# A change to a kernel

A Trainium2 kernel in raw Bass. Each change is traced through the code before it is run; then its result is given, and at the end why.

## The inputs

From the reference program:

~~~python
kernel_name = 'mk_hybrid_d1_jaxref_r8_ef65d2'
~~~

The reference program's inputs, by name, type and shape:

~~~text
L0_attn_a_x: float32 [4, 512, 128]
L0_attn_a_w_qkv: float32 [128, 384]
L0_attn_a_b_qkv: float32 [384]
L0_attn_a_w_proj: float32 [128, 128]
L0_attn_a_b_proj: float32 [128]
L0_attn_b_Wq: float32 [128, 128]
L0_attn_b_bq: float32 [128]
L0_attn_b_Wd: float32 [128, 32]
L0_attn_b_bd: float32 [32]
L0_attn_b_Wu: float32 [32, 256]
L0_attn_b_bu: float32 [256]
L0_attn_b_Wo: float32 [128, 128]
L0_attn_b_bo: float32 [128]
L0_ffn_wqkv: float32 [2, 128, 1536]
L0_ffn_q_scale: float32 [2, 64]
L0_ffn_k_scale: float32 [2, 64]
L0_ffn_wo: float32 [2, 512, 128]
L0_ffn_ln_g: float32 [2, 128]
L0_ffn_ln_b: float32 [2, 128]
L0_ffn_w1: float32 [2, 128, 682]
L0_ffn_b1: float32 [2, 682]
L0_ffn_w2: float32 [2, 341, 128]
L0_ffn_b2: float32 [2, 128]
~~~

## The kernel

This version passes the check below. Parts that the changes do not touch are left out, as marked.

~~~python
from contextlib import ExitStack
import numpy as np
import concourse.bass as bass
from concourse import mybir
F32 = mybir.dt.float32
F32R = mybir.dt.float32r
BF16 = mybir.dt.bfloat16
ACT = mybir.ActivationFunctionType
ALU = mybir.AluOpType
AX_X = mybir.AxisListType.X
P = 128
T = 512
SEQS = 4
CALLS = 2
BANKS = 8
HA, DA = 16, 8
HW, DW, WIN = 8, 64, 64
PAIRS = HW // 2
TILES = T // P
LAYERS = 2
QK_SCALE = 8.0
HID = 341
HID_BLOCKS = [(0, 128), (128, 128), (256, HID - 256)]
MASKED = -1e30
LN_EPS = 1e-5
EXP_AND_LN, SQRT, GELU = "natural_log_exp_and_others", "sqrt_and_others", "gelu_and_others"
ROPE = TILES * 2 * DW
_WIDTHS = [("ident", P), ("center", P), ("block8", P + HA), ("ones", P), ("select", 4 * P), ("minus", 1),
           ("cos", ROPE), ("sin", ROPE)]
CONST = {}
# ... lines 31 to 34 left out
CONST_COLS = _at
TABLES = CONST["cos"][0]
KEPT = CONST["select"][0]
CONSTB = {"ident": (0, P), "mask_first": (P, 2 * P), "mask": (2 * P, 3 * P)}
CONSTB_COLS = 3 * P
def constants():
    c = np.zeros((P, CONST_COLS), np.float32)
    def col(name):
        a, b = CONST[name]
        return c[:, a:b]
    r = np.arange(P)
    col("ident")[:] = np.eye(P)
    quad, lane = r % 32, r[:, None] % 32
# ... lines 48 to 76 left out
class Phase:
    def __init__(self, nc, label):
        self.nc, self.label, self.held, self.ctx = nc, label, {}, ExitStack()
    def __call__(self, name):
        if name not in self.held:
            self.held[name] = self.ctx.enter_context(self.nc.semaphore(f"{self.label}_{name}"))
        return self.held[name]
    def close(self):
        numbers = sorted(x.num for x in self.held.values())
        start = 0
        for i in range(1, len(numbers) + 1):
            if i == len(numbers) or numbers[i] != numbers[i - 1] + 1:
                self.nc.gpsimd.sem_clear(range(numbers[start], numbers[i - 1] + 1))
                start = i
        self.nc.all_engine_barrier(sem_only=True)
        self.ctx.close()
def build(nc, a, out):
    with ExitStack() as top:
        def sb(name, shape, dt=F32, ctx=top):
            return ctx.enter_context(nc.sbuf_tensor(name, shape, dt))
        g = Kept()
        g.x_d = a["L0_attn_a_x"]
        g.psum = top.enter_context(nc.psum_tensor("psum", [P, BANKS, T], F32))
# ... lines 100 to 120 left out
        g.w0_l = sb("w0_l", [P, 3 * T], F32R)
        def cst(name, lo=0, n=None):
            s, e = CONST[name]
            return const[:, s + lo:e if n is None else s + lo + n]
        def cstb(name, lo=0, n=None):
            s, e = CONSTB[name]
            return constb[:, s + lo:e if n is None else s + lo + n]
        g.cst, g.cstb, g.ident = cst, cstb, cst("ident")
        def wqkv_of(layer):
            return a["L0_ffn_wqkv"][layer:layer + 1].rearrange("a p n -> (a p) n")
        def column(v):
            return v.rearrange("(p c) -> p c", c=1)
        def scales_tables_and_weights_b():
# ... lines 134 to 141 left out
                      (g.wu_b[32:33, P:2 * P].rearrange("r (h d) -> r h d", d=DA), bu[1]),
                      (g.wo_b[:, :], a["L0_attn_b_Wo"]), (g.bo_b[:, :], column(a["L0_attn_b_bo"]))]
            for layer in range(LAYERS):
                for i, name in enumerate(("L0_ffn_q_scale", "L0_ffn_k_scale")):
                    v = a[name][layer:layer + 1]
                    at = DW * i
                    pieces.append((g.qks[:, 0, layer, at:at + DW], v.to_broadcast([P, DW])))
                    for half in range(2):
                        dst, src = at + 32 * half, 32 * (1 - half)
                        pieces.append((g.qks[:, 1, layer, dst:dst + 32], v[:, src:src + 32].to_broadcast([P, 32])))
            return pieces
        g.wqkv_of, g.scales_tables_and_weights_b, g.column = wqkv_of, scales_tables_and_weights_b, column
        with ExitStack() as early:
            g.tables = sb("tables", [P, 2 * ROPE], ctx=early)
            g.qks = sb("qks", [P, 2, LAYERS, 2 * DW], ctx=early)
            attention_a(nc, a, g)
        stream(nc, a, g, out)
SHIFTED = [(slice(0, 64), slice(0, T), slice(0, T)), (slice(64, P), slice(1, T), slice(0, T - 1))]
QUADS = HA // 4
SLOTS = 8 * QUADS
E_LAG = 14
ROWS_T = 3 * DA
ROWS_E = ROWS_T + 1
VCOLS = 12
AROUND = sorted([(-32, "turn_x", 0), (-31, "stats", 0), (-27, "turn_n", 0), (-21, "queries_keys", 0),
                 (-16, "stack", 0), (-5, "stack", 1), (2, "values", 0), (4, "stack", 2), (8, "stack", 3),
                 *((8 * quad + 9, "maxima", quad) for quad in range(QUADS)),
                 *((8 * quad + 22, "sums", quad) for quad in range(QUADS)),
                 *((8 * quad + 23, "sums_2", quad) for quad in range(QUADS)),
                 *((8 * quad + 26, "turn_sums", quad) for quad in range(QUADS)),
                 (51, "features", 0), (53, "project", 0), (56, "center_y", 0), (60, "var_y", 0)])
def slots_a():
    plan = []
    for slot in range(AROUND[0][0], SEQS * SLOTS + AROUND[-1][0] + 1):
        if 0 <= slot < SEQS * SLOTS:
            plan.append(("scores", slot))
        if 0 <= slot - E_LAG < SEQS * SLOTS:
            plan.append(("by_key", slot - E_LAG))
        for n in range(SEQS):
            for at, work, quad in AROUND:
                if SLOTS * n + at == slot:
                    plan.append((work, QUADS * n + quad if work in PER_QUAD else n))
    return plan
PER_QUAD = ("stack", "maxima", "sums", "sums_2", "turn_sums")
def attention_a(nc, a, g):
    psum, ident, X, Y = g.psum, g.ident, g.X, g.Y
    plan = slots_a()
    norms = [(work[-1], n) for work, n in plan if work[:6] == "center"]
    number = {x: i for i, x in enumerate(norms)}
    pairs = [x for x in plan if x[0] in ("scores", "by_key")]
    pair_at = {x: i for i, x in enumerate(pairs)}
    singles = []
    for work, i in plan:
        if work == "queries_keys":
            singles += [("q", i), ("k", i)]
        elif work == "stack":
            singles += [("q_stack", i), ("k_stack", i)]
        elif work[:6] == "center" or work[:3] == "var":
            singles += [(work[:-2], number[work[-1], i])]
        elif work not in ("scores", "by_key", "sums_2", "stats"):
            singles += [(work, i)]
    at = {x: i for i, x in enumerate(singles)}
    def pair(work, i):
        return slice(2 * (pair_at[work, i] % 3), 2 * (pair_at[work, i] % 3) + 2)
    def bank(work, i):
        return 6 + at[work, i] % 2
    FREED = {"scores": (("maxed", lambda i: i + 1),), "by_key": (("exped", lambda i: i + 1),),
             "turn_x": (("x_copied", lambda i: i + 1),), "turn_n": (("xc", lambda i: i + 1),),
             "center": (("ln_kept", lambda i: i + 1),),
             "var": (("ln_log", lambda i: i + 1),),
             "q": (("biased", lambda i: 2 * i + 1),), "k": (("biased", lambda i: 2 * i + 2),),
             "values": (("v_copied", lambda i: i + 1),),
             "q_stack": (("q_stacked", lambda i: i + 1),), "k_stack": (("k_stacked", lambda i: i + 1),),
             "maxima": (("row_made", lambda i: i + 1),), "sums": (("o_copied", lambda i: i + 1),),
             "turn_sums": (("divided", lambda i: i + 1),), "features": (("o_ready", lambda i: i + 1),),
             "project": (("x_added", lambda i: i + 1),)}
    def heads(slot):
        return slot // SLOTS, slot // 8, slot // 4 % 2, slot % 4
    with ExitStack() as ctx:
        def sb(name, shape, dt=F32):
            return ctx.enter_context(nc.sbuf_tensor(f"a_{name}", shape, dt))
        XT = sb("XT", [P, 2, 4, P])
        const = sb("const", [P, TABLES - KEPT])
        SELECT = sb("SELECT", [P, 4, P], F32R)
        ln_squared = sb("ln_squared", [P, T])
        CEN = sb("CEN", [P, 2, T])
        LR = sb("LR", [P, T])
        XN = sb("XN", [P, 4, P])
        STATS = sb("STATS", [P, 4, 6])
        MV = sb("MV", [P, 4, 2])
        RS = sb("RS", [P, 2, 4])
        XC = sb("XC", [P, T])
        QF = sb("QF", [P, 2, T])
        QH = sb("QH", [P, 2, T], F32R)
        QL = sb("QL", [P, 2, T], F32R)
        QS = sb("QS", [P, 2, QUADS, T], F32R)
        KS = sb("KS", [P, 2, QUADS, T], F32R)
        VA = sb("VA", [P, 2, 4, HA, VCOLS])
        M = sb("M", [P, 2, 4, 4])
        MROW = sb("MROW", [4, 2, T], F32R)
        PT = sb("PT", [P, 8, 4, T])
        OC = sb("OC", [P, 2, T])
        RD = sb("RD", [P, 2, 4, 4])
        OT = sb("OT", [P, 4, HA, DA])
        ON = sb("ON", [P, T])
        constb_f = ON[:, 0:CONSTB_COLS]
        s = Phase(nc, "a")
        def cst(name):
            lo, hi = CONST[name]
            return g.cst(name) if hi <= KEPT else const[:, lo - KEPT:hi - KEPT]
        block = nc.Block()
        with block:
            @block.sync
            def _(sp):
                def load(dst, src, sem):
                    sp.dma_start(dst, src).then_inc(s(sem), 16)
                def x_of(n):
                    return g.x_d[n:n + 1].rearrange("a (t p) d -> p (a t) d", p=P)
# ... lines 260 to 271 left out
                for work, i in plan:
                    if work == "turn_x" and i + 2 < SEQS:
                        sp.wait_ge(s("x_turned"), i + 1)
                        sp.wait_ge(s("centered" if i else "normed"), 1)
                        load(XT[:, i % 2, :, :], x_of(i + 2), f"x_loaded{i % 2}")
                    elif work == "maxima":
                        n, quad = i // QUADS, i % QUADS
                        sp.wait_ge(s("row_made"), i + 1)
# ... lines 280 to 285 left out
                        todo = todo[8:]
                assert not todo
                for name, n in (("tables", 1), ("const", 1), ("const_a", 1), ("wa", 1), ("bias_in", 5),
                                ("weights", len(pieces))):
                    sp.wait_ge(s(name), 16 * n)
            @block.gpsimd
            def _(pool):
                nc.gpsimd.memset(g.eps[:, :], LN_EPS).then_inc(s("eps"), 1)
                nc.gpsimd.memset(g.tiny[:, :], 1e-24).then_inc(s("eps"), 1)
                for b in range(2):
                    nc.gpsimd.memset(VA[:, b, :, :, :], 0.0).then_inc(s("v_zero"), 1)
                    pool.wait_ge(s("v_zero"), b + 1)
                    nc.gpsimd.memset(VA[:, b, :, :, DA:DA + 1], 1.0).then_inc(s("v_ones"), 1)
                pool.wait_ge(s("eps"), 2)
                def normalize(x, dst, sem):
                    pool.wait_ge(s("ln_kept"), x + 1)
                    pool.wait_ge(s("ln_recip"), x + 1)
                    nc.gpsimd.tensor_tensor(dst, CEN[:, x % 2, :], LR[:, :], ALU.mult).then_inc(s(sem), 1)
                for work, n in plan:
                    if work == "stats" and n:
                        pool.wait_ge(s("stats"), n + 1)
                        pool.wait_ge(s("n_turned"), n)
                        nc.gpsimd.tensor_tensor(XN[:, :, :], XT[:, n % 2, :, :],
# ... lines 309 to 312 left out
                        nc.gpsimd.tensor_tensor(XN[:, :, :], XN[:, :, :],
                                                RS[:, n % 2, :, None].to_broadcast([P, 4, P]), ALU.mult)\
                          .then_inc(s("normed"), 1)
                    elif work == "var_y":
                        normalize(number["y", n], Y[:, n, :], "y_new")
                    elif work == "queries_keys":
                        if n:
                            pool.wait_ge(s("k_stack"), QUADS * n)
                        for w in range(2):
                            pool.wait_ge(s("biased"), 2 * n + w + 1)
                            nc.gpsimd.tensor_copy(QH[:, w, :], QF[:, w, :]).then_inc(s("high"), 1)
                            pool.wait_ge(s("high"), 2 * n + w + 1)
                            nc.gpsimd.tensor_tensor(QL[:, w, :], QF[:, w, :], QH[:, w, :].bitcast(F32), ALU.subtract)\
                                .then_inc(s("low"), 1)
                    elif work == "project" and n == 2:
                        for i in range(3):
                            cols = slice(T * i, T * i + T)
                            pool.wait_ge(s("weights_high"), i + 1)
                            nc.gpsimd.tensor_tensor(g.w0_l[:, cols], g.raw[:, cols], g.w0_h[:, cols].bitcast(F32),
                                                    ALU.subtract).then_inc(s("weights_low"), 1)
                    elif work == "project" and n == 1:
                        pool.wait_ge(s("weights"), 16 * len(g.scales_tables_and_weights_b()))
                        for i, table in enumerate((g.cos, g.sin)):
                            for layer in range(LAYERS):
                                nc.gpsimd.tensor_tensor(
                                    table[:, layer, :, :, :].rearrange("p t w d -> p t (w d)"),
                                    g.tables[:, ROPE * i:ROPE * i + ROPE].rearrange("p (t x) -> p t x", t=TILES),
                                    g.qks[:, i, layer, None, :].to_broadcast([P, TILES, 2 * DW]), ALU.mult)\
                                  .then_inc(s("rope"), 1)
                pool.wait_ge(s("rope"), 2 * LAYERS)
                pool.wait_ge(s("weights_low"), 3)
                pool.wait_ge(s("y_new"), SEQS)
            @block.tensor
            def _(pe):
                def freed(work, i):
                    for name, value in FREED[work]:
                        pe.wait_ge(s(name), value(i))
                def take_pair(work, i):
                    x = pair_at[work, i]
                    if x >= 3:
                        freed(*pairs[x - 3])
                    return psum[:, pair(work, i), :]
                def take(work, i):
                    x = at[work, i]
                    if x >= 2:
                        freed(*singles[x - 2])
                    return psum[:, bank(work, i), :]
                def weighted_sums(i, tiles):
                    n, quad = i // QUADS, i % QUADS
                    dst = psum[:, bank("sums", i), :]
                    for kt in tiles:
                        pe.wait_ge(s("exped"), 8 * i + 4 + kt + 1)
                        for j in range(4):
                            last = nc.tensor.matmul(dst[32 * j:32 * j + VCOLS, :], VA[:, n % 2, kt, 4 * quad + j, :],
                                                    PT[:, (4 * i + j) % 8, kt, :], start=(kt == 0), stop=(kt == 3))
                    return last
                pe.wait_ge(s("const"), 16)
                for work, i in plan:
                    if work == "turn_x":
                        pe.wait_ge(s(f"x_loaded{i % 2}"), 16 * (i // 2 + 1))
                        dst = take("turn_x", i)
                        for t in range(4):
                            last = nc.tensor.transpose(dst[:, P * t:P * t + P], XT[:, i % 2, t, :], ident)
                        last.then_inc(s("x_turned"), 1)
                    elif work == "turn_n":
                        pe.wait_ge(s("normed"), i + 1)
                        dst = take("turn_n", i)
                        for t in range(4):
                            last = nc.tensor.transpose(dst[:, P * t:P * t + P], XN[:, t, :], ident)
                        last.then_inc(s("n_turned"), 1)
                    elif work[:6] == "center":
                        pe.wait_ge(s("x_added"), i + 1)
                        x = number[work[-1], i]
                        nc.tensor.matmul(take("center", x), cst("center"), X[:, i, :], start=True, stop=True)\
                          .then_inc(s("center"), 1)
                    elif work[:3] == "var":
                        x = number[work[-1], i]
                        pe.wait_ge(s("ln_squared"), x + 1)
                        nc.tensor.matmul(take("var", x), cst("ones"), ln_squared[:, :], start=True, stop=True)\
                          .then_inc(s("var"), 1)
                    elif work == "queries_keys":
                        if i == 0:
                            pe.wait_ge(s("wa"), 16)
                        pe.wait_ge(s("xc"), i + 1)
                        for w, kind in enumerate("qk"):
                            nc.tensor.matmul(take(kind, i), g.wa[:, P * w:P * w + P], XC[:, :], start=True, stop=True)\
                              .then_inc(s("projected_qk"), 1)
                    elif work == "values":
                        dst = take("values", i)
                        for t in range(4):
                            last = nc.tensor.matmul(dst[:, P * t:P * t + P], XC[:, P * t:P * t + P],
                                                    g.wa[:, 2 * P:3 * P], start=True, stop=True)
                        last.then_inc(s("projected_v"), 1)
                    elif work == "stack":
                        n, quad = i // QUADS, i % QUADS
                        rows = slice(32 * quad, 32 * quad + 32)
                        if i == 0:
                            pe.wait_ge(s("select"), 1)
                            pe.wait_ge(s("const_a"), 16)
                        for w, kind in enumerate(("q_stack", "k_stack")):
                            pe.wait_ge(s("low"), 2 * n + w + 1)
                            dst = take(kind, i)
# ... lines 415 to 417 left out
                            last.then_inc(s(kind), 1)
                    elif work == "scores":
                        n, quads, j, t = heads(i)
                        if j == 0 and t == 0:
                            pe.wait_ge(s("q_stacked"), quads + 1)
                            pe.wait_ge(s("k_stacked"), quads + 1)
                        dst = take_pair("scores", i)
                        for h in range(2):
                            rows = slice(32 * (2 * j + h), 32 * (2 * j + h) + ROWS_T)
                            last = nc.tensor.matmul(dst[:, h, :], QS[rows, n % 2, quads % QUADS, P * t:P * t + P],
                                                    KS[rows, n % 2, quads % QUADS, :], start=True, stop=True)
                        last.then_inc(s("scored"), 1)
                    elif work == "by_key":
                        n, quads, j, t = heads(i)
                        if j == 0 and t == 0:
                            pe.wait_ge(s(f"row_in{quads % 2}"), 64 * (quads // 2 + 1))
                        dst = take_pair("by_key", i)
                        for h in range(2):
                            rows = slice(32 * (2 * j + h), 32 * (2 * j + h) + ROWS_E)
                            last = nc.tensor.matmul(dst[:, h, :], KS[rows, n % 2, quads % QUADS, P * t:P * t + P],
                                                    QS[rows, n % 2, quads % QUADS, :], start=True, stop=True)
                        last.then_inc(s("scored_by_key"), 1)
                    elif work == "maxima":
                        pe.wait_ge(s("maxed"), 8 * i + 8)
                        dst = take("maxima", i)
                        for t in range(4):
                            last = nc.tensor.transpose(dst[0:4, P * t:P * t + P], M[:, i % 2, t, :], ident)
                        last.then_inc(s("maxima"), 1)
                    elif work == "sums":
                        if i % QUADS == 0:
                            pe.wait_ge(s("v_copied"), i // QUADS + 1)
                        take("sums", i)
                        weighted_sums(i, (0, 1))
                    elif work == "sums_2":
                        weighted_sums(i, (2, 3)).then_inc(s("summed"), 1)
                    elif work == "turn_sums":
                        pe.wait_ge(s("o_copied"), i + 1)
                        dst = take("turn_sums", i)
                        for t in range(4):
                            last = nc.tensor.transpose(dst[:, P * t:P * t + P], OC[:, i % 2, P * t:P * t + P], ident)
                        last.then_inc(s("sums_turned"), 1)
                    elif work == "features":
                        pe.wait_ge(s("divided"), QUADS * (i + 1))
                        dst = take("features", i)
                        for t in range(4):
                            last = nc.tensor.transpose(dst[:, P * t:P * t + P],
                                                       OT[:, t, :, :].rearrange("p h d -> p (h d)"), ident)
                        last.then_inc(s("features"), 1)
                    elif work == "project":
                        if i == 0:
                            pe.wait_ge(s("bias_in"), 5 * 16)
                        pe.wait_ge(s("o_ready"), i + 1)
                        nc.tensor.matmul(take("project", i), g.wpa[:, :], ON[:, :], start=True, stop=True)\
                          .then_inc(s("project"), 1)
            @block.scalar
            def _(act):
                nc.scalar.preload_act_table_set(EXP_AND_LN)
                act.wait_ge(s("const_a"), 16)
                nc.scalar.activation(SELECT[:, :, :], cst("select").rearrange("p (i x) -> p i x", i=4), ACT.Copy)\
                  .then_inc(s("select"), 1)
                for work, i in plan:
                    if work == "turn_x":
                        act.wait_ge(s("x_turned"), i + 1)
                        nc.scalar.activation(X[:, i, :], psum[:, bank("turn_x", i), :], ACT.Copy)\
                          .then_inc(s("x_copied"), 1)
                    elif work == "stats":
                        if i == 0:
                            act.wait_ge(s("eps"), 2)
                        act.wait_ge(s("stats"), i + 1)
                        if i >= 2:
                            act.wait_ge(s("normed"), i - 1)
# ... lines 489 to 491 left out
                        nc.scalar.activation(RS[:, i % 2, :], RS[:, i % 2, :], ACT.Exp, scale=-0.5)\
                          .then_inc(s("rstd"), 1)
                    elif work == "turn_n":
                        act.wait_ge(s("n_turned"), i + 1)
                        if i:
                            act.wait_ge(s("projected_v"), i)
                        nc.scalar.activation(XC[:, :], psum[:, bank("turn_n", i), :], ACT.Copy).then_inc(s("xc"), 1)
                    elif work[:6] == "center":
                        x = number[work[-1], i]
# ... lines 501 to 505 left out
                    elif work[:3] == "var":
# ... lines 507 to 513 left out
                        nc.scalar.activation(LR[:, :], LR[:, :], ACT.Exp, scale=-0.5)\
                          .then_inc(s("ln_recip"), 1)
                    elif work == "queries_keys":
                        for w, kind in enumerate("qk"):
                            act.wait_ge(s("projected_qk"), 2 * i + w + 1)
                            if i:
                                act.wait_ge(s("low"), 2 * i - 1 + w)
                            nc.scalar.activation(QF[:, w, :], psum[:, bank(kind, i), :], ACT.Identity,
                                                 bias=g.bqk[:, w:w + 1]).then_inc(s("biased"), 1)
                    elif work == "values":
                        act.wait_ge(s("projected_v"), i + 1)
                        act.wait_ge(s("v_ones"), 2)
                        if i >= 2:
                            act.wait_ge(s("summed"), QUADS * (i - 1))
                        nc.scalar.activation(VA[:, i % 2, :, :, 0:DA],
                                             psum[:, bank("values", i), :].rearrange("p (t h d) -> p t h d", t=4, d=DA),
                                             ACT.Copy).then_inc(s("v_copied"), 1)
                    elif work == "stack":
                        n, quad = i // QUADS, i % QUADS
                        act.wait_ge(s("q_stack"), i + 1)
                        if n >= 2:
                            act.wait_ge(s("scored_by_key"), 8 * (i - 2 * QUADS) + 8)
                        nc.scalar.activation(QS[:, n % 2, quad, :], psum[:, bank("q_stack", i), :], ACT.Copy)\
                          .then_inc(s("q_stacked"), 1)
                    elif work == "maxima":
                        act.wait_ge(s("maxima"), i + 1)
                        if i >= 2:
                            act.wait_ge(s(f"row_in{i % 2}"), 64 * (i // 2))
                        nc.scalar.activation(MROW[:, i % 2, :], psum[0:4, bank("maxima", i), :], ACT.Copy)\
                          .then_inc(s("row_made"), 1)
                    elif work == "by_key":
                        n, quads, j, t = heads(i)
                        if j == 0 and t == 0 and quads >= 2:
                            act.wait_ge(s("summed"), quads - 1)
                        act.wait_ge(s("scored_by_key"), i + 1)
                        h = (4 * quads + 2 * j) % 8
                        nc.scalar.activation(PT[:, h:h + 2, t, :], psum[:, pair("by_key", i), :], ACT.Exp,
                                             scale=float(DA) ** -0.5).then_inc(s("exped"), 1)
                    elif work == "sums_2":
                        act.wait_ge(s("summed"), i + 1)
                        if i >= 2:
                            act.wait_ge(s("sums_turned"), i - 1)
                        nc.scalar.activation(OC[:, i % 2, :], psum[:, bank("sums", i), :], ACT.Copy)\
                          .then_inc(s("o_copied"), 1)
                    elif work == "project" and i == 2:
                        act.wait_ge(s("weights"), 16 * len(g.scales_tables_and_weights_b()))
                        for j in range(3):
                            cols = slice(T * j, T * j + T)
                            nc.scalar.activation(g.w0_h[:, cols], g.raw[:, cols], ACT.Copy)\
                              .then_inc(s("weights_high"), 1)
                    elif work == "features":
                        act.wait_ge(s("features"), i + 1)
                        if i:
                            act.wait_ge(s("project"), i)
                        else:
                            act.wait_ge(s("tables_cast"), 1)
                            act.wait_ge(s("bias_in"), 5 * 16)
                        nc.scalar.activation(ON[:, :], psum[:, bank("features", i), :], ACT.Identity,
                                             bias=g.bqk[:, 2:3]).then_inc(s("o_ready"), 1)
            @block.vector
            def _(dve):
                dve.wait_ge(s("const_a"), 16)
                dve.wait_ge(s("tables"), 16)
                nc.vector.tensor_copy(g.constb[:, :], constb_f).then_inc(s("tables_cast"), 1)
                dve.wait_ge(s("tables_cast"), 1)
                for work, i in plan:
                    if work == "stats":
                        dve.wait_ge(s(f"x_loaded{i % 2}"), 16 * (i // 2 + 1))
                        if i:
# ... lines 583 to 589 left out
                        for t in range(4):
                            last = nc.vector.bn_aggr(MV[:, t, :], STATS[:, t, :])
                        last.then_inc(s("stats"), 1)
                        if i == 0:
                            dve.wait_ge(s("rstd"), 1)
# ... lines 595 to 598 left out
                    elif work[:6] == "center":
# ... lines 600 to 603 left out
                        nc.vector.tensor_copy(CEN[:, x % 2, :], psum[:, bank("center", x), :]).then_inc(s("ln_kept"), 1)
                    elif work == "stack":
                        n, quad = i // QUADS, i % QUADS
                        dve.wait_ge(s("k_stack"), i + 1)
                        if n >= 2:
                            dve.wait_ge(s("scored_by_key"), 8 * (i - 2 * QUADS) + 8)
                        nc.vector.tensor_scalar(KS[:, n % 2, quad, :], psum[:, bank("k_stack", i), :], cst("minus"), None,
                                                ALU.add).then_inc(s("k_stacked"), 1)
                    elif work == "scores":
                        n, quads, j, t = heads(i)
                        if j == 0 and t == 0 and quads >= 2:
                            dve.wait_ge(s("maxima"), quads - 1)
                        dve.wait_ge(s("scored"), i + 1)
                        nc.vector.tensor_reduce(M[:, quads % 2, t, 2 * j:2 * j + 2], psum[:, pair("scores", i), :],
                                                AX_X, ALU.max).then_inc(s("maxed"), 1)
                    elif work == "turn_sums":
                        n, quad = i // QUADS, i % QUADS
                        dve.wait_ge(s("sums_turned"), i + 1)
                        x = psum[:, bank("turn_sums", i), :].rearrange("p (t j c) -> p t j c", t=4, c=32)
                        nc.vector.reciprocal(RD[:, i % 2, :, :], x[:, :, :, DA]).then_inc(s("den_recip"), 1)
                        dve.wait_ge(s("den_recip"), i + 1)
                        if n and quad == 0:
                            dve.wait_ge(s("features"), n)
                        nc.vector.tensor_tensor(OT[:, :, 4 * quad:4 * quad + 4, :], x[:, :, :, 0:DA],
                                                RD[:, i % 2, :, :, None].to_broadcast([P, 4, 4, DA]), ALU.mult)\
                          .then_inc(s("divided"), 1)
                    elif work == "project":
                        dve.wait_ge(s("project"), i + 1)
                        if i == 0:
                            dve.wait_ge(s("bias_in"), 5 * 16)
                        nc.vector.scalar_tensor_tensor(out=X[:, i, :], in0=psum[:, bank("project", i), :],
                                                       scalar=g.bpa[:, 0:1], in1=X[:, i, :], op0=ALU.add, op1=ALU.add)\
                          .then_inc(s("x_added"), 1)
        s.close()
GROUP_TILES = SEQS * TILES
GROUPS = CALLS * LAYERS * SEQS
TOTAL = GROUPS * TILES
def place(k):
    m = k // TILES
    return m // SEQS % LAYERS, m % SEQS, k % TILES
def last_layer(m):
    return m // SEQS % LAYERS == LAYERS - 1
def last_call(m):
    return m // (SEQS * LAYERS) == CALLS - 1
def of_tile(k):
    return k
def of_group(k):
    return k // TILES if k % TILES == TILES - 1 else None
def of_sequence(k):
    m = k // TILES
    return m % SEQS if k % TILES == TILES - 1 and last_layer(m) and not last_call(m) else None
def of_end(k):
    m = k // TILES
    return m % SEQS if k % TILES == TILES - 1 and last_layer(m) and last_call(m) else None
STEP = {
    "PE": [("latent", 8, of_sequence), ("features_b", 10, of_sequence),
           ("project", 0, of_tile), ("turn", 1, of_tile), ("context", 9, of_sequence), ("project_b", 10, of_sequence),
# ... lines 661 to 680 left out
def engine_plan(engine):
    plan = []
    for step in range(TOTAL + 8):
        for stage, lag, whose in STEP[engine]:
            k = step - lag
            if 0 <= k < TOTAL and whose(k) is not None:
                if stage == "lead" and not 1 <= k < SEQS or stage == "split" and k >= 3:
                    continue
                plan.append((stage, whose(k)))
    return plan
def number_norms():
    norms = [(stage[7:], i) for stage, i in engine_plan("PE") if stage[:7] == "center_"]
    return norms, {x: i for i, x in enumerate(norms)}
def stream(nc, a, g, out):
# ... lines 695 to 702 left out
        elif stage in ("scores", "sums", "keys_b", "tokens_b"):
            order += [(stage, 2 * i), (stage, 2 * i + 1)]
        elif stage in ("turn_p", "turn_p_2"):
# ... lines 706 to 714 left out
        elif stage in ("turn_o", "wo", "w2", "context", "features_b", "project_b", "store"):
            order += [(stage, i)]
    at = {x: i for i, x in enumerate(order)}
    def bank(kind, i):
        return at[kind, i] % BANKS
    FREED = {"q": ("sin_done", lambda i: 2 * i + 1), "k": ("sin_done", lambda i: 2 * i + 2),
# ... lines 721 to 731 left out
    def moved(k):
        return sum(16 if i % TILES == 0 else 32 for i in range(k % 4, k + 1, 4))
    def finals(m):
        return sum(last_layer(i) for i in range(m + 1))
    with ExitStack() as ctx:
        def sb(name, shape, dt=F32):
            return ctx.enter_context(nc.sbuf_tensor(f"f_{name}", shape, dt))
        HH = sb("HH", [P, SEQS, T], F32R)
        HL = sb("HL", [P, SEQS, T], F32R)
# ... lines 741 to 748 left out
        SQ = sb("SQ", [P, 2, T])
        SS = sb("SS", [P, 2, 2 * HW])
        LN = sb("LN", [P, 2, 2 * HW])
        RN = sb("RN", [P, 2, 2 * HW])
        A = sb("A", [P, 2, 2, T])
        BS = sb("BS", [P, 2, 2, T])
        QT = sb("QT", [P, 2, PAIRS, P])
        KT = sb("KT", [P, PAIRS, 2 * TILES, WIN])
        V = sb("V", [P, 4, HW, DW + 1])
        VS = sb("VS", [P, 4, HW, DW + 1])
        NM = sb("NM", [P, 4, PAIRS])
        PW = sb("PW", [P, 4, PAIRS, P])
        PT = sb("PT", [P, 4, PAIRS, P])
        RD = sb("RD", [P, 4, PAIRS])
        ON = sb("ON", [P, 4, PAIRS, DW])
        OT = sb("OT", [P, PAIRS, T])
        mid = sb("mid", [P, T])
        ln_squared = sb("ln_squared", [P, T])
        LR = sb("LR", [P, T])
        gates = sb("gates", [P, 3, T])
        hidden = sb("hidden", [P, 3, T])
        QB = sb("QB", [P, T])
        NEG = sb("NEG", [P, T])
        LAT = sb("LAT", [33, T])
        KB = sb("KB", [P, 4, P])
        NEGK = sb("NEGK", [P, 4, P])
        VB = sb("VB", [P, 4, P + HA])
        CTX = sb("CTX", [P, P + HA])
        DEN = sb("DEN", [P, 4, HA])
        OB = sb("OB", [P, 4, HA, DA])
        OF = sb("OF", [P, T])
        OUT = sb("OUT", [P, 2, 4, P])
# ... lines 781 to 783 left out
                def row(name):
                    return a[name][layer:layer + 1]
# ... lines 786 to 803 left out
        with block:
            @block.sync
            def _(sp):
# ... lines 807 to 810 left out
                for stage, k in engine_plan("SP"):
                    if stage == "values":
                        sp.wait_ge(s("v_copied"), k + 1)
                        if k >= 4:
                            sp.wait_ge(s("sums"), 2 * k - 6)
                        sp.dma_start(VS[WIN:P, k % 4, :, :], V[0:WIN, k % 4, :, :]).then_inc(s(f"moved{k % 4}"), 16)
                        if k % TILES:
# ... lines 818 to 839 left out
                def low_part(n, done, before):
                    for half, (rows, to, of) in enumerate(SHIFTED):
                        nc.gpsimd.tensor_tensor(HL[rows, n, to], Y[rows, n, of], HH[rows, n, to].bitcast(F32),
                                                ALU.subtract).then_inc(s(done), 1)
                        pool.wait_ge(s(done), before + half + 1)
# ... lines 845 to 891 left out
            def _(pe):
                def take(kind, i):
                    x = at[kind, i]
                    if x >= BANKS:
                        earlier, j = order[x - BANKS]
                        name, value = FREED[earlier]
                        if earlier == "turn_p":
                            name = name[j % 2]
                        pe.wait_ge(s(name), value(j))
                    return psum[:, x % BANKS, :]
                def project(k):
                    layer, n, t = place(k)
                    call = k // (GROUP_TILES * LAYERS)
# ... lines 905 to 921 left out
                def turn(k):
                    pe.wait_ge(s("scaled"), k + 1)
                    for w, kind in enumerate(("turned_q", "turned_k")):
                        dst = take(kind, k)
                        for c in range(PAIRS):
                            last = nc.tensor.transpose(dst[:, P * c:P * c + P], A[:, k % 2, w, P * c:P * c + P],
                                                       g.ident)
                        last.then_inc(s("turned"), 1)
                def scores(k):
                    t = k % TILES
                    dst = [take("scores", 2 * k + j) for j in range(2)]
# ... lines 933 to 943 left out
                    for c in range(PAIRS):
                        for w in range(2):
                            for j in range(2):
# ... lines 947 to 951 left out
                                last = nc.tensor.matmul(
                                    dst[j][WIN * w:WIN * w + WIN, P * c:P * c + P].rearrange("p (s x) -> p s x", s=2),
                                    QT[rows, k % 2, c, WIN * w:WIN * w + WIN], keys,
                                    start=False, stop=(c == PAIRS - 1), skip_group_check=True)
                    last.then_inc(s("scores"), 1)
                def turn_p(u):
                    pe.wait_ge(s("exped"), u + 1)
                    dst = take("turn_p", u)
                    for c in range(PAIRS):
                        last = nc.tensor.transpose(dst[:, P * c:P * c + P], PW[:, u % 4, c, :], g.ident)
                    last.then_inc(s("turned_p"), 1)
                def sums(k):
                    pe.wait_ge(s(f"moved{k % 4}"), moved(k))
                    for j in range(2):
                        u = 2 * k + j
                        pe.wait_ge(s(("p_copied", "p_copied_2")[j]), k + 1)
                        dst = take("sums", u)[:, 0:PAIRS * (DW + 1)].rearrange("p (c x) -> p c x", c=PAIRS)
                        for c in range(PAIRS):
                            for w, values in ((0, VS), (1, V)):
                                last = nc.tensor.matmul(
                                    dst[WIN * w:WIN * w + WIN, c, :], PT[:, u % 4, c, WIN * w:WIN * w + WIN],
                                    values[:, k % 4, 2 * c + j, :], start=True, stop=True)
                        last.then_inc(s("sums"), 1)
                def turn_o(k):
                    dst = take("turn_o", k).rearrange("p (cc j q) -> p cc j q", cc=2, j=2)
                    for j in range(2):
                        u = 2 * k + j
                        pe.wait_ge(s("divided"), u + 1)
                        for cc in range(2):
                            last = nc.tensor.transpose(dst[:, cc, j, :],
                                                       ON[:, u % 4, 2 * cc:2 * cc + 2, :].rearrange("p c d -> p (c d)"),
                                                       g.ident)
                    last.then_inc(s("turned_o"), 1)
# ... lines 985 to 1095 left out
            def _(act):
                nc.scalar.preload_act_table_set(EXP_AND_LN)
                for stage, i in engine_plan("ACT"):
# ... lines 1099 to 1106 left out
                    elif stage == "values":
# ... lines 1108 to 1111 left out
                        if k >= 4:
                            act.wait_ge(s("sums"), 2 * (k - 3))
                            act.wait_ge(s(f"moved{(k - 3) % 4}"), moved(k - 3))
                        nc.scalar.activation(V[:, k % 4, :, 0:DW],
                                             psum[:, bank("v", k), :].rearrange("p (h d) -> p h d", d=DW),
                                             ACT.Copy).then_inc(s("v_copied"), 1)
                    elif stage == "turn":
# ... lines 1119 to 1121 left out
                        if k >= 2:
                            act.wait_ge(s("scores"), k - 1)
                        nc.scalar.activation(QT[:, k % 2, :, :],
                                             psum[:, bank("turned_q", k), :].rearrange("p (c x) -> p c x", c=PAIRS),
# ... lines 1126 to 1131 left out
                    elif stage == "soften":
                        for u in (2 * i, 2 * i + 1):
# ... lines 1134 to 1136 left out
                            for c in range(PAIRS):
                                last = nc.scalar.activation(PW[:, u % 4, c, :],
                                                            psum[:, bank("scores", u), P * c:P * c + P], ACT.Exp,
                                                            bias=NM[:, u % 4, c:c + 1])
                            last.then_inc(s("exped"), 1)
                    elif stage == "norm":
                        k = i
# ... lines 1144 to 1150 left out
                    elif stage == "turn_p":
                        u = 2 * i
                        act.wait_ge(s("turned_p"), u + 1)
                        if u >= 4:
                            act.wait_ge(s("sums"), u - 3)
                        nc.scalar.activation(PT[:, u % 4, :, :],
                                             psum[:, bank("turn_p", u), :].rearrange("p (c x) -> p c x", c=PAIRS),
# ... lines 1158 to 1231 left out
            def _(dve):
                def lead(n):
                    for rows, to, of in SHIFTED:
                        last = nc.vector.tensor_copy(HH[rows, n, to], Y[rows, n, of])
                    last.then_inc(s("lead_high"), 1)
# ... lines 1237 to 1246 left out
                for stage, i in engine_plan("DVE"):
# ... lines 1248 to 1274 left out
                    elif stage == "turn_p_2":
                        u = 2 * i + 1
                        dve.wait_ge(s("turned_p"), u + 1)
                        if u >= 4:
                            dve.wait_ge(s("sums"), u - 3)
                        nc.vector.tensor_copy(PT[:, u % 4, :, :],
                                              psum[:, bank("turn_p", u), :].rearrange("p (c x) -> p c x", c=PAIRS))\
                          .then_inc(s("p_copied_2"), 1)
                    elif stage == "soften":
                        dve.wait_ge(s("scores"), i + 1)
                        for u in (2 * i, 2 * i + 1):
                            if u >= 4:
                                dve.wait_ge(s("exped"), u - 3)
                            nc.vector.tensor_reduce(
                                NM[:, u % 4, :], psum[:, bank("scores", u), :].rearrange("p (c x) -> p c x", c=PAIRS),
                                AX_X, ALU.max, negate=True).then_inc(s("maxed"), 1)
                    elif stage == "sums":
                        for u in (2 * i, 2 * i + 1):
                            x = psum[:, bank("sums", u), 0:PAIRS * (DW + 1)].rearrange("p (c x) -> p c x", c=PAIRS)
                            dve.wait_ge(s("sums"), u + 1)
                            nc.vector.reciprocal(RD[:, u % 4, :], x[:, :, DW]).then_inc(s("den_recip"), 1)
                            dve.wait_ge(s("den_recip"), u + 1)
# ... lines 1297 to 1367 left out
                    elif stage == "keys_b":
# ... lines 1369 to 1372 left out
                        for half in range(2):
                            dve.wait_ge(s("keys_b"), 2 * i + half + 1)
                            nc.vector.tensor_scalar(NEGK[:, 2 * half:2 * half + 2, :], halves[half][:, :, 0:P], 0.0, None,
                                                    ALU.min).then_inc(s("k_neg"), 1)
                        for half in range(2):
                            of = slice(2 * half, 2 * half + 2)
# ... lines 1379 to 1415 left out
def kernel(**inputs):
# ... lines 1417 to 1423 left out
    args = {name: nc.dram_tensor(name + "_dram", a.shape, mybir.dt.from_np(a.dtype), kind="ExternalInput").ap()
            for name, a in arrays.items()}
    shape = inputs["L0_attn_a_x"].shape
    out = nc.dram_tensor("out_dram", shape, F32, kind="ExternalOutput").ap()
# ... lines 1428 to 1431 left out
~~~

## The check

Each version is built for the chip and then run in the instruction-level simulator with its race detector on. The run must end, and the outputs must be finite and agree with the reference within bounds. A version can fail by a data race, a semaphore race, a deadlock, NaN or inf, wrong values, a read of memory that it has not written, or a refusal by the build. The simulator fills memory that was never written with NaN and refuses most reads of bytes that still belong to an earlier tile.

## Change 1, to the kernel above

~~~diff
--- before.py
+++ after.py
@@ -163,13 +163,13 @@
 ROWS_T = 3 * DA
 ROWS_E = ROWS_T + 1
 VCOLS = 12
-AROUND = sorted([(-32, "turn_x", 0), (-31, "stats", 0), (-27, "turn_n", 0), (-21, "queries_keys", 0),
-                 (-16, "stack", 0), (-5, "stack", 1), (2, "values", 0), (4, "stack", 2), (8, "stack", 3),
+AROUND = sorted([(-32, "turn_x", 0), (-31, "stats", 0), (-24, "turn_n", 0), (-21, "queries_keys", 0),
+                 (-16, "stack", 0), (-13, "stack", 1), (-7, "values", 0), (-6, "stack", 2), (0, "stack", 3),
                  *((8 * quad + 9, "maxima", quad) for quad in range(QUADS)),
-                 *((8 * quad + 22, "sums", quad) for quad in range(QUADS)),
-                 *((8 * quad + 23, "sums_2", quad) for quad in range(QUADS)),
+                 *((8 * quad + 20 + kt, f"sums{kt}", quad) for quad in range(QUADS) for kt in range(4)),
                  *((8 * quad + 26, "turn_sums", quad) for quad in range(QUADS)),
-                 (51, "features", 0), (53, "project", 0), (56, "center_y", 0), (60, "var_y", 0)])
+                 (51, "features", 0), (56, "project", 0), (59, "center_y", 0), (65, "var_y", 0)])
+FIRST = {("stack", 1): 1, ("values", 0): 3, ("stack", 2): 8, ("stack", 3): 16}
 def slots_a():
     plan = []
     for slot in range(AROUND[0][0], SEQS * SLOTS + AROUND[-1][0] + 1):
@@ -179,10 +179,12 @@
             plan.append(("by_key", slot - E_LAG))
         for n in range(SEQS):
             for at, work, quad in AROUND:
+                if n == 0:
+                    at = FIRST.get((work, quad), at)
                 if SLOTS * n + at == slot:
                     plan.append((work, QUADS * n + quad if work in PER_QUAD else n))
     return plan
-PER_QUAD = ("stack", "maxima", "sums", "sums_2", "turn_sums")
+PER_QUAD = ("stack", "maxima", "sums0", "sums1", "sums2", "sums3", "turn_sums")
 def attention_a(nc, a, g):
     psum, ident, X, Y = g.psum, g.ident, g.X, g.Y
     plan = slots_a()
@@ -198,13 +200,27 @@
             singles += [("q_stack", i), ("k_stack", i)]
         elif work[:6] == "center" or work[:3] == "var":
             singles += [(work[:-2], number[work[-1], i])]
-        elif work not in ("scores", "by_key", "sums_2", "stats"):
+        elif work == "sums0":
+            singles += [("sums", i)]
+        elif work == "sums3":
+            singles += [("sums_done", i)]
+        elif work not in ("scores", "by_key", "sums1", "sums2", "stats"):
             singles += [(work, i)]
-    at = {x: i for i, x in enumerate(singles)}
+    bank_at, occupant, held, last_used = {}, {}, None, [-2, -1]
+    for x, (work, i) in enumerate(singles):
+        if work == "sums_done":
+            last_used[held], held = x, None
+            continue
+        b = min((b for b in range(2) if b != held), key=lambda b: last_used[b])
+        occupant[work, i] = next((y for y in reversed(singles[:x]) if bank_at.get(y) == 6 + b), None)
+        bank_at[work, i] = 6 + b
+        last_used[b] = x
+        if work == "sums":
+            held = b
     def pair(work, i):
         return slice(2 * (pair_at[work, i] % 3), 2 * (pair_at[work, i] % 3) + 2)
     def bank(work, i):
-        return 6 + at[work, i] % 2
+        return bank_at[work, i]
     FREED = {"scores": (("maxed", lambda i: i + 1),), "by_key": (("exped", lambda i: i + 1),),
              "turn_x": (("x_copied", lambda i: i + 1),), "turn_n": (("xc", lambda i: i + 1),),
              "center": (("ln_kept", lambda i: i + 1),),
@@ -353,18 +369,16 @@
                         freed(*pairs[x - 3])
                     return psum[:, pair(work, i), :]
                 def take(work, i):
-                    x = at[work, i]
-                    if x >= 2:
-                        freed(*singles[x - 2])
+                    if occupant[work, i] is not None:
+                        freed(*occupant[work, i])
                     return psum[:, bank(work, i), :]
-                def weighted_sums(i, tiles):
+                def weighted_sums(i, kt):
                     n, quad = i // QUADS, i % QUADS
                     dst = psum[:, bank("sums", i), :]
-                    for kt in tiles:
-                        pe.wait_ge(s("exped"), 8 * i + 4 + kt + 1)
-                        for j in range(4):
-                            last = nc.tensor.matmul(dst[32 * j:32 * j + VCOLS, :], VA[:, n % 2, kt, 4 * quad + j, :],
-                                                    PT[:, (4 * i + j) % 8, kt, :], start=(kt == 0), stop=(kt == 3))
+                    pe.wait_ge(s("exped"), 8 * i + 4 + kt + 1)
+                    for j in range(4):
+                        last = nc.tensor.matmul(dst[32 * j:32 * j + VCOLS, :], VA[:, n % 2, kt, 4 * quad + j, :],
+                                                PT[:, (4 * i + j) % 8, kt, :], start=(kt == 0), stop=(kt == 3))
                     return last
                 pe.wait_ge(s("const"), 16)
                 for work, i in plan:
@@ -443,13 +457,15 @@
                         for t in range(4):
                             last = nc.tensor.transpose(dst[0:4, P * t:P * t + P], M[:, i % 2, t, :], ident)
                         last.then_inc(s("maxima"), 1)
-                    elif work == "sums":
+                    elif work == "sums0":
                         if i % QUADS == 0:
                             pe.wait_ge(s("v_copied"), i // QUADS + 1)
                         take("sums", i)
-                        weighted_sums(i, (0, 1))
-                    elif work == "sums_2":
-                        weighted_sums(i, (2, 3)).then_inc(s("summed"), 1)
+                        weighted_sums(i, 0)
+                    elif work in ("sums1", "sums2"):
+                        weighted_sums(i, int(work[-1]))
+                    elif work == "sums3":
+                        weighted_sums(i, 3).then_inc(s("summed"), 1)
                     elif work == "turn_sums":
                         pe.wait_ge(s("o_copied"), i + 1)
                         dst = take("turn_sums", i)
@@ -549,7 +565,7 @@
                         h = (4 * quads + 2 * j) % 8
                         nc.scalar.activation(PT[:, h:h + 2, t, :], psum[:, pair("by_key", i), :], ACT.Exp,
                                              scale=float(DA) ** -0.5).then_inc(s("exped"), 1)
-                    elif work == "sums_2":
+                    elif work == "sums3":
                         act.wait_ge(s("summed"), i + 1)
                         if i >= 2:
                             act.wait_ge(s("sums_turned"), i - 1)
~~~

### Trace

1. Diff, in order.
 - AROUND: turn_n -27→-24; stacks 1, 2 and 3 to -13, -6 and 0; values 2→-7; sums split into sums0..sums3 at 8·quad+20..23; project 56, center_y 59, var_y 65. This touches QS, KS, VA, XC, the CEN path and banks 6 and 7.
 - FIRST: sequence 0 keeps stack 1 at 1, values at 3, stack 2 at 8, stack 3 at 16.
 - PER_QUAD: new names.
 - singles: "sums" pushed at sums0, a marker "sums_done" at sums3; `at` gives way to `bank_at`, `occupant`, `held`, `last_used`.
 - `take` waits on the occupant; `weighted_sums` does one kt per call.
 - PE and ACT branches renamed; `summed` moves to sums3.

2. Name check. PER_QUAD lists all four sums names, so each carries i = QUADS·n+quad. sums1 and sums2 are excluded from singles. PE handles `"sums0"`, `("sums1", "sums2")` and `"sums3"`; ACT copies at `"sums3"`. No printed engine branch of attention_a still tests "sums" or "sums_2". The old `at` has no printed use left in attention_a. The loop's own `at` in slots_a is rebound before its test and is re-drawn every iteration.

3. Bank arithmetic. In `last_used[held], held = x, None` the right side is formed first, the subscript then uses the old held, and held is cleared last. The first single takes bank 6 (last_used -2), the second bank 7. `occupant` is the newest earlier single in the same bank, and markers never enter `bank_at`. Each take therefore waits for that bank's immediate predecessor.

4. Can another single land in the held bank during sums0..sums3? The allocator excludes held. Could one in the other bank stall? Held slots are 4..7 modulo 8. The others modulo 8 are turn_x 0, turn_n 0, queries_keys 3, stacks 0, 3, 2, 0, values 1, maxima 1, turn_sums 2, features 3, project 0, center 3, var 1; FIRST gives 1, 3, 0, 0. None falls inside, so only pairs in banks 0..5 interleave. Because the zero region is bank × quadrant, their start flags leave the sums partials alone, and the four j groups sit in separate quadrants.

5. Are the sums operands ready? `pe.wait_ge(s("exped"), 8 * i + 4 + kt + 1)`. For i=0, kt=0 that is exped 5, from by_key 4 at slot 18; sums0 is at slot 20. kt=3: exped 8, by_key 7 at slot 21; sums3 at 23. For i=15: exped 125..128, slots 138..141, sums at 140..143. exped 8i+5+kt also covers j=0 for that t. PT reuse: by_key of quads=2 (slot 30) waits summed 1 (slot 23).

6. Stack order and count. Semaphores q_stack and k_stack are counted by i. Sequence 0: slots -16, 1, 8, 16. Sequence 1: 16, 19, 26, 32. At slot 16 the loop runs n=0 first, so i=3 precedes i=4. Needed: scores of quad 1 at 8 (stack at 1), quad 2 at 16 (stack 2 at 8), quad 3 at 24 (stack 3 at 16). The counts are in order.

7. Does Pool deadlock at queries_keys 1? Slot 11 waits `s("k_stack"), QUADS * n` = 4, which PE produces only at slot 16. PE before that needs: scores and by_key up to 16, and stack i=3 with low 2 (sequence 0). ACT at slot 11 waits low 2·1-1+w = 1 and 2, both from sequence 0. None needs low 3. After k_stack 4, Pool gives low 3 and 4, which stack i=4 awaits later in slot 16. Pool's earlier stats 1 (slot 1) served normed for turn_n at slot 8. For n=2: queries_keys at 43, k_stack 8 at slot 32.

8. QS/KS overwritten early? Sequence 2, stack 0 at slot 48 waits scored_by_key 8, plan slot 21. Stack 3 of sequence 2 at 64 waits 32, slot 45. Sequence 3, stack 1 at 83 waits scored_by_key 8·(13-8)+8=48, slot 61. The by-key matmuls are the later readers of a quad, and PE matmuls complete in program order, so the guard covers the score matmuls too. The row DMA for a quad is ahead of by_key through row_in.

9. VA and XC. Values of n=2 at slot 57: ACT waits summed 4·1 = 4, sums3 of quad 3 in sequence 0 at slot 47. n=3: summed 8 at slot 79, values at 89. XC: turn_n 1 at slot 8 waits projected_v 1, slot 3; turn_n 2 at 40 waits 2, slot 25. That count follows both queries_keys matmuls on PE, so XC is free. v_copied precedes sums0 (3 before 20, 25 before 52).

10. Tail of a sequence. Project 0 at 56, features at 51 waiting divided 4 (turn_sums at 50). DVE turn_sums of sequence 1 quad 0 at 58 waits features 1. ACT features 1 at 83 waits project 1 (56). center 59 waits x_added; var 65 waits ln_squared; pool at 65 takes var_y 0 before stats 3. The next center is at 91, so the center/var order is kept.

11. Center's bank. FREED for center names only ln_kept; ACT's center lines and DVE's neighbours are left out, so a direct ACT read of the bank cannot be excluded. After center 0, sums of i=5 takes the other bank at 60; at 64 the q_stack of sequence 2 takes center's bank. By then PE has waited at sums3, slot 63, for exped of by_key plan slot 61, which ACT issues after its slot-59 center work. ScalarE is strict FIFO as the Trainium skill's tensor-engine page states, so such a read would have finished. Closed for the printed order; no later single reuses the bank sooner.

12. Same-bank adjacency. After each sums3 the held bank counts as newest, so the next single takes the other. When the sums bank comes round, the take waits o_copied i+1, issued by ACT at sums3, whose own wait (sums_turned i-1) is turn_sums of i-2, earlier. q then k, and q_stack then k_stack, always fall in different banks, since no hold is open there.

13. Weighing. All four streams walk one plan, and every printed wait points to an earlier item or to the same item's producer. The riskiest new ordering is Pool's stall at queries_keys 1, closed by stack i=3 preceding i=4 in slot 16 and by ACT's `low` counts of 1 and 2. No printed line yields a race, a lost bank or a wrong count. The remaining doubt is in the unseen ACT and DVE norm lines. The forecast is a pass.

Verdict before the run: it passes the check (chance of passing: 87 in 100).

### Result

The version passed the check.

## Why change 1 passed

A near version deadlocked:

~~~text
DeadlockException: Deadlock detected!
simulate(): machine quiescent with 32 timeline(s) still parked — deadlock:
  core 0 I-1927: parked on SemWait { wait: SyncWait { sync_type: semaphore, id: 140, ant_name: Some("a_projected_v"), wait_mode: sem_ge_imm, wait_value: Some(1), wait_reg: None }, receive_overhead_ns: 8 }
  core 0 I-205: parked on SemWait { wait: SyncWait { sync_type: semaphore, id: 123, ant_name: Some("a_k_stack"), wait_mode: sem_ge_imm, wait_value: Some(4), wait_reg: None }, receive_overhead_ns: 8 }
[cut]
~~~

From that version to this one:

~~~diff
--- before.py
+++ after.py
@@ -170,5 +170,5 @@
                  *((8 * quad + 26, "turn_sums", quad) for quad in range(QUADS)),
                  (51, "features", 0), (56, "project", 0), (59, "center_y", 0), (65, "var_y", 0)])
-FIRST = {("stack", 1): 2, ("values", 0): 10, ("stack", 2): 8, ("stack", 3): 16}
+FIRST = {("stack", 1): 1, ("values", 0): 3, ("stack", 2): 8, ("stack", 3): 16}
 def slots_a():
     plan = []
~~~

The tightest place is the first `values` against the second `turn_n`. XC is one buffer, so ACT's `turn_n` of sequence 1, slot 32-24=8, waits `s("projected_v"), i` = 1. PE must issue `values` of sequence 0 before anything that needs that copy. `("values", 0): 3` does this: slot 3 precedes slot 8, and its bank's occupant is `q_stack` 1, freed by ACT at slot 1.

The near version had `("values", 0): 10`. Its singles then ran q_stack 2, k_stack 2, turn_n 1 (slot 8), maxima 0 (slot 9), values 0 (slot 10). With no sums bank held, banks alternate, so `values` takes turn_n 1's bank and PE waits `"turn_n": (("xc", lambda i: i + 1),)` = xc 2. ACT gives xc 2 only after projected_v 1, which PE gives only after that take: a cycle.

The message shows the ACT side as `a_projected_v` at 1 (likely turn_n 1's wait; the instruction is not named). The `a_k_stack` wait at 4 is likely Pool's queries_keys 1, a consequence: k_stack 4 comes from PE at slot 16, past the block. The rule comes from the code; the printed part of the message fits it, but PE's wait on xc is not in that part. The stack 1 move from 2 to 1 is not needed for this cycle (not run alone).

On a chip. No chip run of this version is shown, and a pass in the simulator leaves that open.

The trace in hindsight. The forecast was right. Step 9 decided it: "turn_n 1 at slot 8 waits projected_v 1, slot 3". It checks the order but not whether PE's bank take for `values` could itself depend on turn_n's copy; here the occupant is q_stack 1, so it does not.

Step 13 is false in "every printed wait points to an earlier item or to the same item's producer": Pool's queries_keys 1 at slot 11 waits k_stack 4, produced at slot 16, as step 7 says. Its "All four streams walk one plan" also miscounts: five streams, SP, Pool, PE, ACT and DVE, each loop over `plan`. It also ranks that stall as riskiest, whereas the near run's cycle is ACT's projected_v wait against PE's bank take.

Step 11 rested partly on left-out ACT center lines. The pass settles, in the simulator, the doubt left there and in step 13 about the unseen norm lines.

To carry over. When a schedule table moves stages that share one buffer and a rotating pair of PSUM banks, list the bank occupants in issue order, and check that the stage freeing the buffer comes before the stage that overwrites it, or needs nothing from behind that stage's wait (as with Pool's queries_keys 1 and k_stack 4), and does not take a bank which that overwriting copy must free.
